# A change to a kernel

A Trainium2 kernel in Tile for eight cores. Each change is traced through the code before it is run; then its result is given, and at the end why.

## The inputs

From the reference program:

~~~python
kernel_name = 'mk_xattn_ffn_d1_seqx_r2_58cb96'
~~~

The reference program's inputs, by name, type and shape, before any split over the cores:

~~~text
x: bfloat16 [2, 2048, 512]
ctx_768: bfloat16 [2, 77, 384]
L0_xattn_Wq: bfloat16 [512, 512]
L0_xattn_bq: bfloat16 [512]
L0_xattn_Wk: bfloat16 [384, 512]
L0_xattn_bk: bfloat16 [512]
L0_xattn_Wv: bfloat16 [384, 512]
L0_xattn_bv: bfloat16 [512]
L0_xattn_Wo: bfloat16 [512, 512]
L0_xattn_bo: bfloat16 [512]
L0_ffn_U1: bfloat16 [512, 128]
L0_ffn_V1: bfloat16 [128, 2048]
L0_ffn_b1: bfloat16 [2048]
L0_ffn_U2: bfloat16 [2048, 128]
L0_ffn_V2: bfloat16 [128, 512]
L0_ffn_b2: bfloat16 [512]
~~~

## The kernel

This version passes the check below.

~~~python
import concourse.tile as tile
import concourse.bass as bass
from concourse import mybir
from concourse.libnrt import PhysicalAddress, logical_to_physical_core_id
from concourse.kernels.custom_comms.operand import get_peer_info
BF = mybir.dt.bfloat16
F32 = mybir.dt.float32
ACT = mybir.ActivationFunctionType
OP = mybir.AluOpType
ENG = mybir.EngineType
AX = mybir.AxisListType
NT = 4
H, D, NKV = 16, 32, 77
C, CKV, R, FF = 512, 384, 128, 2048
SCALE = D ** -0.5
CLAMP = 1e4
D_MIN, D_MAX = 1e-30, 1e30
LOADS = 'x0 x1 ctx wq wk x2 wv x3'.split()
ATTN = (
    "bs10 bs11 ba10 ba11 sq0 pw11 ct:0 tabe rr0 nm10@D nm11@D xt0:1 xt1:2 xe0@D ce xe1@A q0:1 bs12 bt:2 k:0 be "
    "q1:3 ba12 qe0@A ke pw12 nm12@D s0 bs13 xb0 xt2:1 e00 v:0 ba13 xe2@D qe1@D pw13 q2:1 e10 ve xb2 nm13@D s1 "
    "qe2@D xt3:0 xb1 e01 av1_0:3 xe3@D av0_0:1 rc1_0 q3:0 rc0_0 mu1_0 e11 xb3 mu0_0 ot0:1 qe3@A av0_1:3 oe0@D "
    "s2 rc0_1 av1_1:1 mu0_1 uc:2 e02 rc1_1 wo0:0 ue e12 mu1_1 ot1:1 x10 av1_2:2 oe1@A av0_2:3 bs20 s3 y0:1 "
    "rc1_2 e03 mu1_2 wo1:0 rc0_2 ba20 mu0_2 pw20 e13 ye0@D ot2:3 x11 pp0:1 oe2@A av0_3:2 pe0 av1_3:0 bs21 tab "
    "pt0:1 wo2:3 rc0_3 rc1_3 ba21 pf0 pw21 mu0_3 y1:1 fa mu1_3 ye1@A fm:2 fl ot3:0 x12 pp1:2 oe3@A pe1 "
).split()
FFN = (
    "bs22 up0_0@A:1 x1b1 pt1:0 up1_0@D:0 g0_0@A ba22 pf1 pw22 wo3:0 zb1_0@D x1b2 y2:2 up0_1@A:0 ye2@D g1_0@D "
    "x1b0 x13 pp2:2 dn0_0:3 pe2 g0_1@A bs23 dn1_0 x1b3 pt2:2 up1_1@P:1 qq0 pf2 ba23 pw23 vv0:2 g1_1@P up0_2@A:0 "
    "oo0 dn0_1:3 g0_2@A dn1_1 y3:2 qq1 vv1:3 up1_2@P:1 oo1 ye3@A pp3:2 g1_2@P dn0_2:3 pe3 pt3:2 pf3 dn1_2 "
    "up1_3@P:1 qq2 vv2:3 g1_3@P up0_3@P:0 oo2 dn1_3:3 g0_3@P up2_3@D:1 qq1_3 vv1_3:3 zb2_3@D dn0_3:2 g2_3@D "
    "qq0_3 oo1_3 vv0_3:2 dn2_3:0 oo0_3 qq2_3 vv2_3:0 oo2_3 "
).split()
def input_shard_spec():
    return {
        "x": ("core_a", ("core_b", "hbm"), None),
        "ctx_768": ("core_a", None, None),
    }
def kernel(tc, ins, outs):
    nc = tc.nc
    out = outs[0][:, :, :].flatten_outer_dims()
    x_d = ins["x"][:, :, :].flatten_outer_dims()
    ctx_d = ins["ctx_768"][:, :, :].flatten_outer_dims()
    W = {k: ins["L0_xattn_" + k] for k in ("Wq", "bq", "Wk", "bk", "Wv", "bv", "Wo", "bo")}
    W.update({k: ins["L0_ffn_" + k] for k in ("U1", "V1", "b1", "U2", "V2", "b2")})
    with (
        tc.sbuf_pool(name="const", bufs=1) as cp,
        tc.sbuf_pool(name="work", bufs=2) as wp,
        tc.psum_pool(name="ps", bufs=1) as pp,
    ):
        recv = [cp.tile([128, 8, C], BF, name=f"recv{t}") for t in range(NT)]
        osb = [cp.tile([128, C], BF, name=f"osb{t}") for t in range(NT)]
        with tc.collective(replica_groups=[list(range(8))],
                           shared_outs=[recv[t][:] for t in range(NT)], sems=len(PIECES)) as cc:
            body(tc, nc, cp, wp, pp, x_d, ctx_d, W, osb)
            send(tc, nc, cc, recv, osb, out)
class Live(dict):
    @staticmethod
    def _key(k):
        return tuple(i if isinstance(i, (int, str)) else "loop" for i in k) if isinstance(k, tuple) else k
    def __setitem__(self, k, v):
        super().__setitem__(self._key(k), v)
    def __getitem__(self, k):
        return super().__getitem__(self._key(k))
LAST = [(0, 64), (64, 32), (96, 32)]
PIECES = [(3, *LAST[int(step[2])]) if step.endswith("_3") else (int(step[2]), 0, 128)
          for step in FFN if step.startswith("oo")]
def send(tc, nc, cc, recv, osb, out):
    for arm in tc.SwitchCoreId([ENG.Pool, ENG.SP], n=512):
        rank = arm.logical % 8
        dst = PhysicalAddress.from_phys(
            logical_to_physical_core_id(arm.logical - rank, arm.node_id_4), node_id=arm.node_id_4)
        if rank == 0:
            cc.wait_entry_barrier(synchronizes=[recv[0][:]])
            tiles = out.rearrange("(r t p) c -> t p r c", r=8, p=128)
            for i, (t, lo, n) in enumerate(PIECES):
                nc.sync.dma_start(out=out[t * 128 + lo:t * 128 + lo + n, :], in_=osb[t][lo:lo + n, :])
                cc.wait_inc(cc.sems[i], 16 * 3 + 8 * 4, acquire=[recv[t][lo:lo + n]])
                nc.sync.dma_start(out=tiles[t, lo:lo + n, 1:8, :], in_=recv[t][lo:lo + n, 1:8, :])
        else:
            info = get_peer_info(arm.pa, dst)
            for i, (t, lo, n) in enumerate(PIECES):
                cc.remote_dma(recv[t][lo:lo + n, rank, :], osb[t][lo:lo + n, :], remote_sem=cc.sems[i],
                              pid=dst.pnc, routing_id=dst.rid, dma_engine_mask=info.peer_dma_mask)
def body(tc, nc, cp, wp, pp, x_d, ctx_d, W, osb):
    def per_tile(name, shape, dt=BF):
        return cp.tile([shape[0], NT] + shape[1:], dt, name=name)
    def at(big, t):
        if isinstance(t, int):
            return big[:, t]
        names = " ".join(f"d{i}" for i in range(len(big.shape) - 2))
        return big[:, bass.ds(t, 1)].rearrange(f"p o {names} -> p (o d0) {names[2:]}")
    x = per_tile("x", [128, C])
    ctx = cp.tile([NKV, CKV], BF, name="ctx")
    wk = cp.tile([128, 3, C], BF, name="wk")
    wv = cp.tile([128, 3, C], BF, name="wv")
    wq = cp.tile([128, 4, C], BF, name="wq")
    wo = cp.tile([128, 4, C], BF, name="wo")
    u1 = cp.tile([128, 4, R], BF, name="u1")
    v1 = cp.tile([128, FF], BF, name="v1")
    u2 = cp.tile([128, 16, R], BF, name="u2")
    v2 = cp.tile([128, C], BF, name="v2")
    brow = cp.tile([24, 128], BF, name="brow")
    b1r = cp.tile([128, 128], BF, name="b1r")
    bvb = cp.tile([NKV, C], BF, name="bvb")
    bob = cp.tile([128, C], BF, name="bob")
    b2b = cp.tile([128, C], BF, name="b2b")
    zero = cp.tile([128, 512], BF, name="zero")
    nc.vector.memset(zero[:], 0.0)
    nc.vector.memset(b1r[:], 0.0)
    def kxc(w):
        return W[w][:, :].rearrange("(k p) c -> p k c", p=128)
    def rows(w):
        return W[w][:].rearrange("(r c) -> r c", c=128)
    first = {"ctx": (ctx[:], ctx_d), "wk": (wk[:], kxc("Wk")), "wq": (wq[:], kxc("Wq")), "wv": (wv[:], kxc("Wv"))}
    first.update({f"x{t}": (x[:, t], x_d[t * 128:(t + 1) * 128, :]) for t in range(NT)})
    for name in LOADS:
        nc.sync.dma_start(out=first[name][0], in_=first[name][1])
        if name == LOADS[4]:
            nc.sync.dma_start(out=brow[0:4, :], in_=rows("bq"))
            nc.sync.dma_start(out=brow[4:8, :], in_=rows("bk"))
            nc.sync.dma_start(out=brow[8:24, :], in_=rows("b1"))
    nc.sync.dma_start(out=bvb[:], in_=W["bv"][:].partition_broadcast(NKV))
    nc.sync.dma_start(out=bob[:], in_=W["bo"][:].partition_broadcast(128))
    nc.sync.dma_start(out=wo[:], in_=kxc("Wo"))
    nc.sync.dma_start(out=u1[:], in_=kxc("U1"))
    nc.sync.dma_start(out=v1[:], in_=W["V1"][:, :])
    nc.sync.dma_start(out=b1r[0:16, :], in_=rows("b1"))
    nc.sync.dma_start(out=u2[:], in_=kxc("U2"))
    nc.sync.dma_start(out=v2[:], in_=W["V2"][:, :])
    nc.sync.dma_start(out=b2b[:], in_=W["b2"][:].partition_broadcast(128))
    ident = cp.tile([128, 128], BF, name="ident")
    nc.gpsimd.memset(ident[:], 0.0)
    nc.gpsimd.affine_select(out=ident[:], in_=ident[:], compare_op=OP.not_equal, fill=1.0, base=0,
                            pattern=[[-1, 128]], channel_multiplier=1)
    mhalf = cp.tile([128, 1], F32, name="mhalf")
    nc.gpsimd.memset(mhalf[:], -0.5)
    eps = cp.tile([128, 1], F32, name="eps")
    nc.gpsimd.memset(eps[:], 1e-5)
    onec = cp.tile([128, 128], BF, name="onec")
    nc.gpsimd.memset(onec[:], 1.0 / C)
    ones = cp.tile([128, 1], BF, name="ones")
    nc.gpsimd.memset(ones[:], 1.0)
    vaug = cp.tile([NKV, H, D + 1], BF, name="vaug")
    nc.gpsimd.memset(vaug[:, :, D:D + 1], 1.0)
    warm = cp.tile([128, 1], F32, name="warm")
    nc.scalar.activation(warm[:], zero[:, 0:1], ACT.Sqrt)
    ctxT = cp.tile([128, 3, NKV], BF, name="ctxT")
    bcol = cp.tile([128, 24], F32, name="bcol")
    kT = cp.tile([128, 4, NKV], BF, name="kT")
    u1c = cp.tile([128, 4, R], BF, name="u1c")
    rdall = per_tile("rdall", [128, 2, 8], F32)
    xn = per_tile("xn", [128, C])
    xT = per_tile("xT", [128, 4, 128])
    xb = per_tile("xb", [128, C], F32)
    qT = per_tile("qT", [128, 4, 128])
    pT = per_tile("pT", [NKV, 4, 4, 128])
    on = per_tile("on", [128, H, D])
    oT = per_tile("oT", [128, 4, 128])
    x1 = per_tile("x1", [128, C])
    x1b = per_tile("x1b", [128, C], F32)
    x1T = per_tile("x1T", [128, 4, 128])
    pr = per_tile("pr", [128, R])
    p1 = per_tile("p1", [R, 128])
    hf = per_tile("hf", [128, 16, 128])
    q2 = per_tile("q2", [R, 128])
    nc.vector.memset(q2[:, NT - 1], 0.0)
    stt = [per_tile(f"st{n}", [128, 6], F32) for n in range(2)]
    mvt = [per_tile(f"mv{n}", [128, 2], F32) for n in range(2)]
    vet = [per_tile(f"ve{n}", [128, 1], F32) for n in range(2)]
    rst = [per_tile(f"rs{n}", [128, 1], F32) for n in range(2)]
    ps = Live()
    def mm(slot, shape, dt=F32):
        return pp.tile(shape, dt, name=f"m{slot}", tag=f"m{slot}")
    def ss(slot, shape=[128, 2, 512]):
        return pp.tile(shape, F32, name=f"s{slot}", tag=f"s{slot}")
    def copy(eng, dst, src):
        if eng == "A":
            nc.scalar.copy(dst, src)
        else:
            nc.vector.tensor_copy(dst, src)
    def stats(n, t, src):
        nc.vector.bn_stats(at(stt[n], t), src)
    def aggr(n, t):
        nc.vector.bn_aggr(at(mvt[n], t), at(stt[n], t))
    def rstd(n, t):
        nc.gpsimd.tensor_tensor(at(vet[n], t), at(mvt[n], t)[:, 1:2], eps[:], OP.add)
        nc.gpsimd.tensor_tensor(at(rst[n], t), at(vet[n], t), mhalf[:], OP.pow)
    def transpose4(slot, src):
        pt = mm(slot, [128, 4, 128], BF)
        for k in range(4):
            nc.tensor.transpose(pt[:, k, :], src[:, k * 128:(k + 1) * 128], ident[:])
        return pt
    def ct(t, o):
        ps["ct"] = mm(o, [128, 3, 128], BF)
        for k in range(3):
            nc.tensor.transpose(ps["ct"][:, k, 0:NKV], ctx[:, k * 128:(k + 1) * 128], ident[0:NKV, 0:NKV])
    def ce(t, o):
        nc.vector.tensor_copy(ctxT[:], ps["ct"][:, :, 0:NKV])
    def bt(t, o):
        ps["bt"] = mm(o, [128, 24], BF)
        nc.tensor.transpose(ps["bt"][:], brow[:], ident[0:24, 0:24])
    def be(t, o):
        nc.vector.tensor_copy(bcol[:], ps["bt"][:])
    def k(t, o):
        pk = ps["k"] = mm(o, [128, 4, NKV])
        for m in range(4):
            for c in range(3):
                nc.tensor.matmul(pk[:, m, :], wk[:, c, m * 128:(m + 1) * 128], ctxT[:, c, :],
                                 start=(c == 0), stop=(c == 2))
    def ke(t, o):
        nc.vector.tensor_tensor(kT[:], ps["k"][:], bcol[:, 4:8].unsqueeze(2).to_broadcast([128, 4, NKV]), OP.add)
    def v(t, o):
        pv = ps["v"] = mm(o, [128, C])
        for c in range(3):
            nc.tensor.matmul(pv[0:NKV, :], ctxT[:, c, :], wv[:, c, :], start=(c == 0), stop=(c == 2))
    def ve(t, o):
        nc.vector.tensor_tensor(vaug[:, :, 0:D], ps["v"][0:NKV, :].rearrange("p (h d) -> p h d", d=D),
                                bvb[:].rearrange("p (h d) -> p h d", d=D), OP.add)
    def uc(t, o):
        pc = ps["uc"] = mm(o, [128, R])
        for c in range(4):
            nc.tensor.matmul(pc[:], onec[:], u1[:, c, :], start=(c == 0), stop=(c == 3))
    def ue(t, o):
        nc.vector.tensor_tensor(u1c[:], u1[:], ps["uc"][:].unsqueeze(1).to_broadcast([128, 4, R]), OP.subtract)
    def bs1(t, o):
        stats(0, t, at(x, t))
    def ba1(t, o):
        aggr(0, t)
    def pw1(t, o):
        rstd(0, t)
    def sq0(t, o):
        nc.scalar.activation(vet[0][:, 0], mvt[0][:, 0, 1:2], ACT.Sqrt, bias=eps[:])
    def rr0(t, o):
        nc.vector.reciprocal(rst[0][:, 0], vet[0][:, 0])
    def tabe(t, o):
        nc.scalar.activation(warm[:], zero[:, 0:1], ACT.Exp)
    def nm1(t, o):
        eng = nc.gpsimd if o == "P" else nc.vector
        eng.tensor_scalar(at(xn, t), at(x, t), at(mvt[0], t)[:, 0:1], at(rst[0], t), OP.subtract, OP.mult)
    def xt(t, o):
        ps["xt", t] = transpose4(o, at(xn, t))
    def xe(t, o):
        copy(o, at(xT, t), ps["xt", t][:])
    def q(t, o):
        pq = ps["q", t] = mm(o, [128, 4, 128])
        for m in range(4):
            for c in range(4):
                nc.tensor.matmul(pq[:, m, :], wq[:, c, m * 128:(m + 1) * 128], at(xT, t)[:, c, :],
                                 start=(c == 0), stop=(c == 3))
    def qe(t, o):
        pq = ps["q", t]
        if o == "A":
            for m in range(4):
                nc.scalar.activation(at(qT, t)[:, m, :], pq[:, m, :], ACT.Identity, bias=bcol[:, m:m + 1])
        else:
            nc.vector.tensor_tensor(at(qT, t), pq[:], bcol[:, 0:4].unsqueeze(2).to_broadcast([128, 4, 128]), OP.add)
    def s(t, o):
        ps["s", t] = [ss(i, [128, 2, 4, 128]) for i in range(2)]
        for m in range(4):
            for j in range(4):
                nc.tensor.matmul(ps["s", t][j // 2][0:NKV, j % 2, m, :], kT[32 * j:32 * j + 32, m, :],
                                 at(qT, t)[32 * j:32 * j + 32, m, :], start=True, stop=True)
    def e(t, i):
        nc.scalar.activation(at(pT, t)[:, 2 * i:2 * i + 2], ps["s", t][i][0:NKV], ACT.Exp, scale=SCALE)
    def av(t, b, o):
        po = ps["av", t, b] = mm(o, [128, 8, D + 1])
        for i in range(8):
            m, j = (b * 8 + i) // 4, i % 4
            nc.tensor.matmul(po[:, i, :], at(pT, t)[:, j, m, :], vaug[:, b * 8 + i, :], start=True, stop=True)
    def rc(t, b):
        po = ps["av", t, b]
        nc.vector.reciprocal(at(rdall, t)[:, b].unsqueeze(2), po[:, :, D:D + 1])
    def mu(t, b):
        po = ps["av", t, b]
        rd = at(rdall, t)[:, b].unsqueeze(2)
        nc.vector.tensor_tensor(at(on, t)[:, b * 8:b * 8 + 8], po[:, :, 0:D], rd.to_broadcast([128, 8, D]), OP.mult)
    def ot(t, o):
        ps["ot", t] = transpose4(o, at(on, t).rearrange("p h d -> p (h d)"))
    def oe(t, o):
        copy(o, at(oT, t), ps["ot", t][:])
    def wo_(t, o):
        pw = ps["wo", t] = mm(o, [128, C])
        for c in range(4):
            nc.tensor.matmul(pw[:], at(oT, t)[:, c, :], wo[:, c, :], start=(c == 0), stop=(c == 3))
    def xb_(t, o):
        nc.gpsimd.tensor_tensor(at(xb, t), at(x, t), bob[:], OP.add)
    def x1_(t, o):
        nc.vector.tensor_tensor(at(x1, t), ps["wo", t][:], at(xb, t), OP.add)
    def bs2(t, o):
        stats(1, t, at(x1, t))
    def ba2(t, o):
        aggr(1, t)
    def pw2(t, o):
        rstd(1, t)
    def x1b_(t, o):
        nc.gpsimd.tensor_tensor(at(x1b, t), at(x1, t), b2b[:], OP.add)
    def y(t, o):
        ps["y", t] = transpose4(o, at(x1, t))
    def ye(t, o):
        copy(o, at(x1T, t), ps["y", t][:])
    def pp_(t, o):
        p = ps["pp", t] = mm(o, [128, R])
        for c in range(4):
            nc.tensor.matmul(p[:], at(x1T, t)[:, c, :], u1c[:, c, :], start=(c == 0), stop=(c == 3))
    def pe(t, o):
        nc.vector.tensor_scalar(at(pr, t), ps["pp", t][:], at(rst[1], t), None, OP.mult)
    def pt(t, o):
        ps["pt", t] = mm(o, [128, 128], BF)
        nc.tensor.transpose(ps["pt", t][:], at(pr, t), ident[:])
    def pf(t, o):
        nc.vector.tensor_copy(at(p1, t), ps["pt", t][:])
    def part(t, c):
        return (0, 16, *LAST[c]) if t == NT - 1 else (8 * c, 8, 0, 128)
    def up(t, c, slot, mode):
        f0, nf, t0, n = part(t, c)
        z = ps["up", t, c] = ss(slot, [128, nf, n])
        for b in range(2):
            h = nf // 2
            if mode == "P":
                nc.tensor.matmul(z[:, h * b:h * b + h, :], b1r[:],
                                 ident[:, f0 + h * b:f0 + h * b + h].unsqueeze(2).to_broadcast([128, h, n]),
                                 start=True, stop=False)
            for i in range(h * b, h * b + h):
                nc.tensor.matmul(z[:, i, :], v1[:, (f0 + i) * 128:(f0 + i + 1) * 128], at(p1, t)[:, t0:t0 + n],
                                 start=(mode != "P"), stop=(mode != "P" or i == h * b + h - 1))
    def zb(t, c, mode):
        f0, nf, _, n = part(t, c)
        nd = nf if mode == "D" else nf // 2
        zs = ps["zb", t, c] = wp.tile([128, nd, n], F32, name=f"zb{nd}", tag=f"zb{nd * n}")
        b1 = bcol[:, 8 + f0:8 + f0 + nd].unsqueeze(2).to_broadcast([128, nd, n])
        nc.vector.tensor_tensor(zs[:], ps["up", t, c][:, 0:nd, :], b1, OP.add)
    def g(t, c, mode):
        f0, nf, t0, n = part(t, c)
        z, h, gelu = ps["up", t, c], at(hf, t)[:, f0:f0 + nf, t0:t0 + n], ACT.Gelu_apprx_tanh
        if mode == "P":
            nc.scalar.activation(h, z[:], gelu)
            return
        nd = {"A": 0, "D": nf, "DA": nf // 2}[mode]
        for i in range(nd, nf):
            nc.scalar.activation(h[:, i, :], z[:, i, :], gelu, bias=bcol[:, 8 + f0 + i:9 + f0 + i])
        if nd:
            nc.scalar.activation(h[:, 0:nd], ps["zb", t, c][:], gelu)
    def dn(t, c, o):
        f0, nf, t0, n = part(t, c)
        if o is not None:
            ps["dn", t] = mm(o, [128, n])
        for f in range(f0, f0 + nf):
            nc.tensor.matmul(ps["dn", t][:], u2[:, f, :], at(hf, t)[:, f, t0:t0 + n], start=(f == 0), stop=(f == 15))
    def qq(t, c):
        _, _, t0, n = part(t, c)
        nc.vector.tensor_copy(at(q2, t)[:, t0:t0 + n], ps["dn", t][:])
    def vv(t, o):
        ps["v2", t] = mm(o, [128, C])
        nc.tensor.matmul(ps["v2", t][:], at(q2, t), v2[:], start=True, stop=True)
    def oo(t, c):
        _, _, t0, n = part(t, c)
        rows = slice(t0, t0 + n)
        nc.vector.tensor_tensor(osb[t][rows], ps["v2", t][rows], at(x1b, t)[rows], OP.add)
    def tab(t, o):
        nc.scalar.activation(warm[:], zero[:, 0:1], ACT.Gelu_apprx_tanh)
    def fa(t, o):
        rd = rdall[:].rearrange("p t b h -> p (t b h)")
        cl = cp.tile([128, NT * H], F32, name="cl")
        ok = ps["ok"] = cp.tile([128, NT * H], BF, name="ok")
        nc.vector.tensor_scalar(cl[:], rd, 1 / D_MAX, 1 / D_MIN, OP.max, OP.min)
        nc.vector.tensor_tensor(ok[:], cl[:], rd, OP.is_equal)
    def fm(t, o):
        ps["fm"] = mm(o, [1, NT * H])
        nc.tensor.matmul(ps["fm"][:], ones[:], ps["ok"][:], start=True, stop=True)
    def fl(t, o):
        cnt = ps["cnt"] = cp.tile([1, 1], mybir.dt.int32, name="cnt")
        with nc.allow_low_precision(reason="a count of at most 8192"):
            nc.vector.tensor_reduce(cnt[:], ps["fm"][:], AX.X, OP.add)
    def safe_scores(t):
        sc4 = [ss(i) for i in range(2)]
        qs = wp.tile([128, 4, 128], BF, name="qs", tag="qs")
        nc.vector.tensor_copy(qs[:], at(qT, t))
        for m in range(4):
            for j in range(4):
                nc.tensor.matmul(sc4[j // 2][:, j % 2, m * NKV:(m + 1) * NKV], qs[32 * j:32 * j + 32, m, :],
                                 kT[32 * j:32 * j + 32, m, :], start=True, stop=True)
        for i in range(2):
            sv = sc4[i][:, :, 0:4 * NKV].rearrange("p j (m k) -> p j m k", k=NKV)
            sc = wp.tile([128, 2, 4, NKV], F32, name="sc", tag="sc")
            mx = wp.tile([128, 2, 4], F32, name="mx", tag="mx")
            ex = wp.tile([128, 2, 4, NKV], BF, name="ex", tag="ex")
            nc.vector.tensor_scalar(sc[:], sv, SCALE, CLAMP, OP.mult, OP.min)
            nc.vector.tensor_scalar_max(sc[:], sc[:], -CLAMP)
            nc.vector.tensor_reduce(mx[:], sc[:], AX.X, OP.max)
            nc.vector.tensor_tensor(sc[:], sc[:], mx[:].unsqueeze(3).to_broadcast([128, 2, 4, NKV]), OP.subtract)
            nc.scalar.activation(ex[:], sc[:], ACT.Exp)
            for jj in range(2):
                tp = mm(2 * i + jj, [128, 4, 128], BF)
                for m in range(4):
                    nc.tensor.transpose(tp[0:NKV, m, :], ex[:, jj, m, :], ident[:])
                nc.vector.tensor_copy(at(pT, t)[:, 2 * i + jj], tp[0:NKV])
    def safe_attention(t):
        safe_scores(t)
        for b in range(2):
            av(t, b, b)
            rc(t, b)
            mu(t, b)
        for step, o in ((ot, 2), (oe, "D"), (wo_, 3), (x1_, None), (bs2, None), (ba2, None), (pw2, None), (y, 0), (ye, "D"),
                        (pp_, 1), (pe, None), (pt, 2), (pf, None)):
            step(t, o)
    steps = dict(ct=ct, ce=ce, bt=bt, be=be, k=k, ke=ke, v=v, ve=ve, uc=uc, ue=ue, bs1=bs1, ba1=ba1, sq0=sq0, rr0=rr0, tabe=tabe, pw1=pw1, nm1=nm1, xt=xt,
                 xe=xe, q=q, qe=qe, s=s, ot=ot, oe=oe, wo=wo_, xb=xb_, x1=x1_, bs2=bs2, ba2=ba2, pw2=pw2, x1b=x1b_, y=y, ye=ye,
                 pp=pp_, pe=pe, pt=pt, pf=pf, tab=tab, fa=fa, fm=fm, fl=fl)
    def issue(step):
        step, _, slot = step.partition(":")
        step, _, opt = step.partition("@")
        slot = int(slot) if slot else None
        if step in steps:
            steps[step](None, slot)
            return
        name, t = step[:-1], int(step[-1])
        if name in steps:
            steps[name](t, opt or slot)
        elif name in ("e0", "e1"):
            e(t, int(name[1]))
        elif name[:2] in ("rc", "mu"):
            {"rc": rc, "mu": mu}[name[:2]](t, int(name[2]))
        elif name[:2] in ("qq", "oo"):
            {"qq": qq, "oo": oo}[name[:2]](t, int(name[2:3] or 0))
        elif name[:2] == "vv":
            vv(t, slot)
        elif name[:2] in ("av", "dn"):
            {"av": av, "dn": dn}[name[:2]](t, int(name[2]), slot)
        elif name[:2] == "up":
            up(t, int(name[2]), slot, opt)
        else:
            {"zb": zb, "g0": g, "g1": g, "g2": g}[name[:2]](t, int(name[-2]), opt)
    with tc.manual_schedule(engines={ENG.PE, ENG.Activation, ENG.DVE, ENG.Pool}):
        wz = ss(0)
        for _ in range(8):
            nc.tensor.matmul(wz[:, 0, :], zero[:, 0:128], zero[:], start=True, stop=True)
        for step in ATTN:
            issue(step)
        count = nc.values_load(ps["cnt"][:])
        with tc.If(count < 128 * NT * H):
            with tc.For_i(0, NT) as t:
                safe_attention(t)
        for step in FFN:
            issue(step)
~~~

## The check

Each version is built for the chip and then run in the instruction-level simulator with its race detector on. The run must end, and the outputs must be finite and agree with the reference within bounds. A version can fail by a data race, a semaphore race, a deadlock, NaN or inf, wrong values, a read of memory that it has not written, or a refusal by the build. The simulator fills memory that was never written with NaN and refuses most reads of bytes that still belong to an earlier tile. Tile gives a tile its slot at its first write; tiles of one tag take their slots in the order in which the code first writes them, while other ready work may be reordered; a deadlock over slots is found when the kernel is built.

## Change 1, to the kernel above

~~~diff
--- before.py
+++ after.py
@@ -16,20 +16,18 @@
 CLAMP = 1e4
 D_MIN, D_MAX = 1e-30, 1e30
 LOADS = 'x0 x1 ctx wq wk x2 wv x3'.split()
-ATTN = (
+ORDER = (
     "bs10 bs11 ba10 ba11 sq0 pw11 ct:0 tabe rr0 nm10@D nm11@D xt0:1 xt1:2 xe0@D ce xe1@A q0:1 bs12 bt:2 k:0 be "
-    "q1:3 ba12 qe0@A ke pw12 nm12@D s0 bs13 xb0 xt2:1 e00 v:0 ba13 xe2@D qe1@D pw13 q2:1 e10 ve xb2 nm13@D s1 "
-    "qe2@D xt3:0 xb1 e01 av1_0:3 xe3@D av0_0:1 rc1_0 q3:0 rc0_0 mu1_0 e11 xb3 mu0_0 ot0:1 qe3@A av0_1:3 oe0@D "
-    "s2 rc0_1 av1_1:1 mu0_1 uc:2 e02 rc1_1 wo0:0 ue e12 mu1_1 ot1:1 x10 av1_2:2 oe1@A av0_2:3 bs20 s3 y0:1 "
-    "rc1_2 e03 mu1_2 wo1:0 rc0_2 ba20 mu0_2 pw20 e13 ye0@D ot2:3 x11 pp0:1 oe2@A av0_3:2 pe0 av1_3:0 bs21 tab "
-    "pt0:1 wo2:3 rc0_3 rc1_3 ba21 pf0 pw21 mu0_3 y1:1 fa mu1_3 ye1@A fm:2 fl ot3:0 x12 pp1:2 oe3@A pe1 "
-).split()
-FFN = (
-    "bs22 up0_0@A:1 x1b1 pt1:0 up1_0@D:0 g0_0@A ba22 pf1 pw22 wo3:0 zb1_0@D x1b2 y2:2 up0_1@A:0 ye2@D g1_0@D "
-    "x1b0 x13 pp2:2 dn0_0:3 pe2 g0_1@A bs23 dn1_0 x1b3 pt2:2 up1_1@P:1 qq0 pf2 ba23 pw23 vv0:2 g1_1@P up0_2@A:0 "
-    "oo0 dn0_1:3 g0_2@A dn1_1 y3:2 qq1 vv1:3 up1_2@P:1 oo1 ye3@A pp3:2 g1_2@P dn0_2:3 pe3 pt3:2 pf3 dn1_2 "
-    "up1_3@P:1 qq2 vv2:3 g1_3@P up0_3@P:0 oo2 dn1_3:3 g0_3@P up2_3@D:1 qq1_3 vv1_3:3 zb2_3@D dn0_3:2 g2_3@D "
-    "qq0_3 oo1_3 vv0_3:2 dn2_3:0 oo0_3 qq2_3 vv2_3:0 oo2_3 "
+    "q1:3 ba12 qe0@A ke pw12 nm12@D s0 bs13 xb2 xt2:1 e00 v:0 ba13 xe2@D qe1@D pw13 q2:1 e10 ve xb1 nm13@D s1 "
+    "qe2@D xt3:0 xb3 e01 av1_0:3 xe3@D av0_0:1 rc1_0 q3:0 rc0_0 e11 mu0_0 xb0 mu1_0 ot0:3 qe3@A av0_1:1 oe0@D "
+    "s2 rc0_1 av1_1:3 mu0_1 uc:2 e02 rc1_1 wo0:0 mu1_1 ue e12 ot1:3 x10 oe1@A s3 x1b0 bs20 av0_2:3 e03 y0:0 "
+    "rc0_2 av1_2:2 mu0_2 wo1:1 rc1_2 e13 ba20 mu1_2 pw20 ye0@D ot2:2 x11 pp0:0 oe2@A av0_3:3 pe0 av1_3:1 x1b1 "
+    "tab bs21 pt0:0 wo2:2 pf0 ba21 rc1_3 rc0_3 pw21 mu1_3 y1:0 fa up0_0@A:1 ye1@A mu0_3 x12 ot3:3 g0_0@A pp1:0 "
+    "oe3@D up1_0@DA:0 x1b2 bs22 wo3:3 pe1 zb1_0@DA pt1:0 y2:2 g1_0@DA pf1 fm:1 up0_1@A:1 ye2@D fl ba22 pp2:2 "
+    "x13 pw22 dn0_0:1 g0_1@A dn1_0 x1b3 pe2 bs23 pt2:2 up1_1@P:0 qq0 fb pf2 ba23 vv0:2 g1_1@P up0_2@A:1 oo0 "
+    "pw23 dn0_1:1 g0_2@A dn1_1 y3:2 up1_2@P:0 ye3@D qq1 vv1:1 g1_2@P pp3:2 oo1 dn0_2:3 pe3 pt3:2 dn1_2 pf3 "
+    "up1_3@D:0 qq2 vv2:3 zb1_3@D up0_3@P:1 oo2 g1_3@D dn1_3:3 g0_3@P qq1_3 vv1_3:3 dn0_3:2 oo1_3 up2_3@P:1 "
+    "qq0_3 vv0_3:2 g2_3@P oo0_3 dn2_3:3 qq2_3 vv2_3:3 oo2_3 "
 ).split()
 def input_shard_spec():
     return {
@@ -50,10 +48,32 @@
     ):
         recv = [cp.tile([128, 8, C], BF, name=f"recv{t}") for t in range(NT)]
         osb = [cp.tile([128, C], BF, name=f"osb{t}") for t in range(NT)]
-        with tc.collective(replica_groups=[list(range(8))],
-                           shared_outs=[recv[t][:] for t in range(NT)], sems=len(PIECES)) as cc:
-            body(tc, nc, cp, wp, pp, x_d, ctx_d, W, osb)
+        flags = cp.tile([1, 8, 1], F32, name="flags")
+        flag = cp.tile([1, 1], F32, name="flag")
+        count = cp.tile([1, 1], mybir.dt.int32, name="count")
+        redo = cp.tile([128, NT, C], BF, name="redo")
+        redone = cp.tile([128, 8, NT, C], BF, name="redone")
+        group = [list(range(8))]
+        with tc.collective(replica_groups=group, shared_outs=[flags[:]] + [recv[t][:] for t in range(NT)],
+                           sems=len(PIECES) + 1) as cc:
+            def tell():
+                cc.remote_dma_broadcast_einops(flags[:], flag[:], remote_sem=cc.sems[-1], repeat="R p f -> S p R f")
+            safe = body(tc, nc, cp, wp, pp, x_d, ctx_d, W, osb, flag, tell, redo)
             send(tc, nc, cc, recv, osb, out)
+            cc.wait_inc(cc.sems[-1], 16, acquire=[flags[:]])
+        with nc.allow_low_precision(reason="a count of at most 65536"):
+            nc.vector.tensor_reduce(count[:], flags[:].rearrange("p r f -> p (r f)"), AX.X, OP.add)
+        total = nc.values_load(count[:])
+        with tc.If(total < 8 * 128 * NT * H):
+            safe()
+            with tc.collective(replica_groups=group, shared_outs=[redone[:]], sems=1) as cc:
+                cc.remote_dma_broadcast_einops(redone[:].rearrange("p r t c -> p r (t c)"),
+                                               redo[:].rearrange("p t c -> p (t c)"),
+                                               remote_sem=cc.sems[0], repeat="R p f -> S p R f")
+                cc.wait_inc(cc.sems[0], 16, acquire=[redone[:]])
+            tiles = out.rearrange("(r t p) c -> t p r c", r=8, p=128)
+            for t in range(NT):
+                nc.sync.dma_start(out=tiles[t], in_=redone[:, :, t, :])
 class Live(dict):
     @staticmethod
     def _key(k):
@@ -64,7 +84,7 @@
         return super().__getitem__(self._key(k))
 LAST = [(0, 64), (64, 32), (96, 32)]
 PIECES = [(3, *LAST[int(step[2])]) if step.endswith("_3") else (int(step[2]), 0, 128)
-          for step in FFN if step.startswith("oo")]
+          for step in ORDER if step.startswith("oo")]
 def send(tc, nc, cc, recv, osb, out):
     for arm in tc.SwitchCoreId([ENG.Pool, ENG.SP], n=512):
         rank = arm.logical % 8
@@ -82,7 +102,7 @@
             for i, (t, lo, n) in enumerate(PIECES):
                 cc.remote_dma(recv[t][lo:lo + n, rank, :], osb[t][lo:lo + n, :], remote_sem=cc.sems[i],
                               pid=dst.pnc, routing_id=dst.rid, dma_engine_mask=info.peer_dma_mask)
-def body(tc, nc, cp, wp, pp, x_d, ctx_d, W, osb):
+def body(tc, nc, cp, wp, pp, x_d, ctx_d, W, osb, flag, tell, redo):
     def per_tile(name, shape, dt=BF):
         return cp.tile([shape[0], NT] + shape[1:], dt, name=name)
     def at(big, t):
@@ -311,7 +331,7 @@
     def pf(t, o):
         nc.vector.tensor_copy(at(p1, t), ps["pt", t][:])
     def part(t, c):
-        return (0, 16, *LAST[c]) if t == NT - 1 else (8 * c, 8, 0, 128)
+        return (0, 16, *LAST[c]) if isinstance(t, int) and t == NT - 1 else (8 * c, 8, 0, 128)
     def up(t, c, slot, mode):
         f0, nf, t0, n = part(t, c)
         z = ps["up", t, c] = ss(slot, [128, nf, n])
@@ -356,7 +376,8 @@
     def oo(t, c):
         _, _, t0, n = part(t, c)
         rows = slice(t0, t0 + n)
-        nc.vector.tensor_tensor(osb[t][rows], ps["v2", t][rows], at(x1b, t)[rows], OP.add)
+        dst = osb[t] if isinstance(t, int) else at(redo, t)
+        nc.vector.tensor_tensor(dst[rows], ps["v2", t][rows], at(x1b, t)[rows], OP.add)
     def tab(t, o):
         nc.scalar.activation(warm[:], zero[:, 0:1], ACT.Gelu_apprx_tanh)
     def fa(t, o):
@@ -369,9 +390,9 @@
         ps["fm"] = mm(o, [1, NT * H])
         nc.tensor.matmul(ps["fm"][:], ones[:], ps["ok"][:], start=True, stop=True)
     def fl(t, o):
-        cnt = ps["cnt"] = cp.tile([1, 1], mybir.dt.int32, name="cnt")
-        with nc.allow_low_precision(reason="a count of at most 8192"):
-            nc.vector.tensor_reduce(cnt[:], ps["fm"][:], AX.X, OP.add)
+        nc.vector.tensor_reduce(flag[:], ps["fm"][:], AX.X, OP.add)
+    def fb(t, o):
+        tell()
     def safe_scores(t):
         sc4 = [ss(i) for i in range(2)]
         qs = wp.tile([128, 4, 128], BF, name="qs", tag="qs")
@@ -395,18 +416,26 @@
                 for m in range(4):
                     nc.tensor.transpose(tp[0:NKV, m, :], ex[:, jj, m, :], ident[:])
                 nc.vector.tensor_copy(at(pT, t)[:, 2 * i + jj], tp[0:NKV])
-    def safe_attention(t):
+    def safe_tile(t):
         safe_scores(t)
         for b in range(2):
             av(t, b, b)
             rc(t, b)
             mu(t, b)
         for step, o in ((ot, 2), (oe, "D"), (wo_, 3), (x1_, None), (bs2, None), (ba2, None), (pw2, None), (y, 0), (ye, "D"),
-                        (pp_, 1), (pe, None), (pt, 2), (pf, None)):
+                        (pp_, 1), (pe, None), (pt, 2), (pf, None), (x1b_, None)):
             step(t, o)
+        for c in range(2):
+            up(t, c, c, "D")
+            zb(t, c, "D")
+            g(t, c, "D")
+            dn(t, c, None if c else 0)
+        qq(t, 0)
+        vv(t, 3)
+        oo(t, 0)
     steps = dict(ct=ct, ce=ce, bt=bt, be=be, k=k, ke=ke, v=v, ve=ve, uc=uc, ue=ue, bs1=bs1, ba1=ba1, sq0=sq0, rr0=rr0, tabe=tabe, pw1=pw1, nm1=nm1, xt=xt,
                  xe=xe, q=q, qe=qe, s=s, ot=ot, oe=oe, wo=wo_, xb=xb_, x1=x1_, bs2=bs2, ba2=ba2, pw2=pw2, x1b=x1b_, y=y, ye=ye,
-                 pp=pp_, pe=pe, pt=pt, pf=pf, tab=tab, fa=fa, fm=fm, fl=fl)
+                 pp=pp_, pe=pe, pt=pt, pf=pf, tab=tab, fa=fa, fm=fm, fl=fl, fb=fb)
     def issue(step):
         step, _, slot = step.partition(":")
         step, _, opt = step.partition("@")
@@ -435,11 +464,9 @@
         wz = ss(0)
         for _ in range(8):
             nc.tensor.matmul(wz[:, 0, :], zero[:, 0:128], zero[:], start=True, stop=True)
-        for step in ATTN:
+        for step in ORDER:
             issue(step)
-        count = nc.values_load(ps["cnt"][:])
-        with tc.If(count < 128 * NT * H):
-            with tc.For_i(0, NT) as t:
-                safe_attention(t)
-        for step in FFN:
-            issue(step)
+    def safe():
+        with tc.For_i(0, NT) as t:
+            safe_tile(t)
+    return safe
~~~

### Trace

1. The diff, hunk by hunk.
 - `ATTN` and `FFN` merge into `ORDER`. Slots m0-m3 and s0/s1 are reassigned, `fb` is added, and `up1_0`/`zb1_0`/`g1_0` use mode `DA`.
 - `kernel` gains const tiles `flags`, `flag`, `count`, `redo`, `redone`, one more semaphore, a broadcast, a final `tc.If`, and a second collective on `redone`.
 - `PIECES` reads `ORDER`.
 - `body` takes `flag, tell, redo`.
 - `part` and `oo` accept a loop index.
 - `fl` writes `flag` in F32, and `fb` calls `tell()`.
 - `safe_tile` runs through the whole FFN and is returned as `safe`.

2. PSUM slots, first trips. `ct:0`, `xt0:1`, `xt1:2`; then `q0:1` after `xe0`, `bt:2` after `xe1`, `k:0` after `ce`, and `q1:3` takes a fresh slot. `xt2:1` follows `qe0`, `v:0` follows `ke`, `q2:1` follows `xe2`, `xt3:0` follows `ve`, `av1_0:3` follows `qe1`, `av0_0:1` follows `qe2`. Every last reader is issued before the next writer of its tag.

3. Slots, middle. `ot0:3` needs `av1_0` drained, and `rc1_0` and `mu1_0` precede it. `av0_1:1` follows `mu0_0`, `av1_1:3` follows `oe0`, `wo0:0` follows `qe3`, `av1_2:2` follows `ue`, `wo1:1` follows `mu0_1`, `av1_3:1` follows `x11`. `up0_0@A:1` takes s1 after `e13`, and `up1_0@DA:0` takes s0 after `e03`. `fm:1` follows `mu1_3`, and `dn0_0:1` follows `fl`. No cycle appears.

4. Slots, last. `up1_3@D:0` follows `g1_2`, `up0_3@P:1` follows `g0_2`, `up2_3@P:1` follows `g0_3`. `dn1_3:3` follows `oo2`, `vv1_3:3` follows `qq1_3`, `dn0_3:2` follows `pf3`, `vv0_3:2` follows `qq0_3`, `dn2_3:3` follows `oo1_3`, `vv2_3:3` follows `qq2_3`. Slots close here without a deadlock. PSUM is 4 m-banks plus 2 × 2 s-banks, which is 8.

5. Does `DA` leave part of `hf` unwritten? For tile 0, c=1: `f0=8, nf=8`, and `zb` covers `nd=4` blocks. `g` takes blocks 4..7 straight from `z` with a bias column and blocks 0..3 from `zb`. All eight are written.

6. Can mode P on the last tile disturb accumulation? `up2_3@P` has 16 × 32 = 512 fp32, one bank, with h=8. The second half's `start=True` clears the bank's bits only after the first half's group has finished; PE matmuls complete in program order. The Trainium skill's PSUM page says that such a start clears bits, not data, so the first half survives. `up0_3` has 8 × 64 = 512 per half, one bank each.

7. Are unfinished columns of `q2` read by `vv1_3`? `nc.vector.memset(q2[:, NT - 1], 0.0)` covers them. `oo1_3` takes only rows 64..95.

8. Is `rdall` complete at `fa`? `rc1_3 rc0_3` precede it, and tiles 0-2 are earlier. `fm` then gives 64 columns of up to 128, and `fl` sums them to 8192. Eight cores give 65536 = 8 * 128 * 4 * 16, exact in F32. The test `total <` is therefore false for healthy inputs. The integer reduce keeps `allow_low_precision`; `fl` now outputs F32, so it needs none.

9. Is `flag` written before the broadcast reads it? `fl` is issued before `fb`, on DVE, and Tile adds the semaphore. The broadcast's count of 16 is used the same way for `flags` and `redone`; the helper's body is not printed, so how its eight sources make 16 stays open.

10. In the rare path, `part` with a loop index now returns `(8*c, 8, 0, 128)`, and `Live` maps the index to `"loop"`. `redo` is written by `oo` before its broadcast. The pools are still open where `safe()` is called. `out` is written by the same `nc.sync` queue twice; Tile's tracking supplies that wait.

11. Space. `redone` is 8 × 4 × 512 × 2 = 32768 bytes per partition and `redo` 4096, beside `recv` at 4 × 8192 = 32768. That growth is large, so the const pool is added in bytes.
 - recv 32768, osb 4096, flags/flag/count 40, redo 4096, redone 32768: 73768.
 - x 4096, ctx 768, wk+wv 6144, wq+wo 8192: 92968.
 - u1 1024, v1 4096, u2 4096, v2 1024: 103208.
 - brow+b1r 512, bvb+bob+b2b+zero 4096: 107816.
 - ident+onec 512, mhalf+eps+ones+warm 14, vaug 1056: 109398.
 - ctxT 462, bcol 96, kT 616, u1c 1024, rdall 256: 111852.
 - xn+xT 8192, xb 8192, qT 4096, pT 16384: 148716.
 - on+oT+x1 12288, x1b 8192, x1T 4096, pr+p1 2048: 175340.
 - hf 16384, q2 1024, the st/mv/ve/rs pairs 320: 193068.
 - cl 256, ok 128: 193452.

12. Work pool, `bufs=2`. `zb1024` comes from `zb(t, c, "D")` in `safe_tile`: 2 × 4096 = 8192. `zb512` comes from `zb1_0@DA` and `zb1_3@D`: 2 × 2048 = 4096. Then qs 2048, sc 4928, mx 64, ex 2464. The sum is 21792, so the total is 215244 before any padding.

13. The limit: the Trainium skill's SBUF page gives 224 KiB active per partition, about 208 KiB after the DMA-descriptor scratch, which is 212992. 215244 exceeds it by 2252. The same sum without the five new tiles is 178340, which fits.

14. Could slots be shared to close the gap? Every const tile has its own name, and `bufs=1` gives one slot per tag. `redone` thus gets a slot of its own, although `recv` is dead by then. Tiles with fewer partitions, such as `pT` on 77, still reserve their bytes on all 128. Only a smaller scratch reserve would make it fit, and the printed lines set none.

15. Weighing. The schedule, slots, counts and bank groups close. The space total passes the usable size by about 2 KiB on every schedule, and it would be met at build time, before any run. The remaining doubt is the exact reserve, and after it the unprinted broadcast helper. The forecast is a refusal by the build for lack of SBUF.

Verdict before the run: the build refuses it (chance of passing: 38 in 100).

### Result

The version was refused by the build.

~~~text
ValueError: Not enough space for pool "work" with 21.3125 kb per partition, max_allocated=0 in MemoryType.SB. There was 18.65625 kb per partition left
Pool allocated at kernel.py:56
~~~

## Trying a fix

Steps 11 to 13 already found this fault. The 21792 bytes of step 12 are the message's 21.3125 kb for pool "work" once `ex` is padded by 32 bytes; 18.65625 kb were left. At least 2720 bytes must go, and `x1`, dead before `redo` is written, can share its 4096.

~~~diff
--- before.py
+++ after.py
@@ -178,5 +178,5 @@
     on = per_tile("on", [128, H, D])
     oT = per_tile("oT", [128, 4, 128])
-    x1 = per_tile("x1", [128, C])
+    x1 = redo
     x1b = per_tile("x1b", [128, C], F32)
     x1T = per_tile("x1T", [128, 4, 128])
~~~

One [128, NT, C] bf16 tile fewer raises the space left from 19104 to 23200 bytes against 21824 wanted, with 1376 over. In the loop `y` and `x1b_` read a tile's slice before `oo` overwrites it, `oo` itself reads only `x1b` and PSUM, and nothing later wants the old value. The risks left are faults that the refusal hid, in the unprinted broadcast helper or in the collective inside `tc.If`; they weigh more than the space. Chance of passing: 77 in 100.

The patched version passed the check.

The run confirms that giving `x1` the storage of `redo` lets pool `work` fit, and no second fault appeared; it was not run on a chip. The patch cures the fault for the check, and keeps the broadcast, `redone` and the whole recomputation. It gives up a separate `redo`, so the old `x1` is lost once `oo` has run in the loop. Whether the check's inputs enter the `tc.If` is not shown, so the shared tile there is not proven. The change's own `redone`, beside `recv`, is another place to mend.

## Why change 1 failed

The rule comes from the message: pool `work` must fit in what is left per partition. `cp` is opened before `wp`, and its `bufs=1` gives each name a slot of its own, so `redo` and `redone` add to `x1` and `recv` even where those are dead. Before the change none of the five new tiles existed, and both pools fitted together. Any repair that frees enough bytes serves; sharing one dead tile does.

On a chip. The build refuses this version, so no program exists and nothing reaches a chip.

The trace in hindsight. Steps 11 to 13 decided it, and they hold: `redone` was priced, both pools were added and the total set against 212992. Step 14 is false where it says that only a smaller scratch reserve would make it fit: a name gets a slot of its own only if it is a tile of its own, and the patch fits by letting `x1` and `redo` be one tile.

The sums were stated "before any padding". Padding the printed const tiles to 32 bytes gives 193728. From 212992 less the space left, 193888 bytes were taken, and the remaining 160 belong to no printed line.

The message is consistent with a usable size of 208 KiB, but it does not print that size. Step 9's open question closes on the tools' rule that each of eight senders of a `repeat=` push adds 2, making 16. The refused version ran nothing of steps 2 to 10. The patched version passed with that schedule and those slots unchanged, which agrees with their finding no deadlock.

To carry over. When a change adds or enlarges tiles, add up every slot of all SBUF pools open together in bytes, padded and times `bufs`, against about 208 KiB per partition; if the sum is over, look for a tile that is dead before the new one is written and use it again.
